# A change to a kernel

A Trainium2 kernel in raw Bass. Each change is traced through the code before it is run; then its result is given, and at the end why.

## The inputs

From the reference program:

~~~python
kernel_name = 'mk_prb_d1_jaxref_r8_c9dc63'
_drawn_inputs = setup_inputs
def setup_inputs(seed: int=0):
    np.random.seed(seed)
    _w = jnp.asarray
    def _L0_attn_setup():
        import jax, jax.numpy as jnp
        import numpy as np
        HEADS = 16
        SCALE = 8.0
        EPS = 1e-12
        def _l2norm(t):
            n = jnp.sqrt(jnp.sum(t * t, axis=-1, keepdims=True))
            return t / jnp.maximum(n, EPS)
        key = jax.random.key(seed)
        k0, k1, k2, k3, k4 = jax.random.split(key, 5)
        b, n, d = (1, 512, 128)
        w_scale = 1.0 / np.sqrt(d)
        return {'x': jax.random.normal(k0, (b, n, d), dtype=jnp.float32), 'Wq': jax.random.normal(k1, (d, d), dtype=jnp.float32) * w_scale, 'Wk': jax.random.normal(k2, (d, d), dtype=jnp.float32) * w_scale, 'Wv': jax.random.normal(k3, (d, d), dtype=jnp.float32) * w_scale, 'Wo': jax.random.normal(k4, (d, d), dtype=jnp.float32) * w_scale}
    _L0_attn_in = _L0_attn_setup()
    def _L0_ffn_setup():
        import jax, jax.numpy as jnp
        import numpy as np
        B, S, H, M, E, K = (4, 256, 128, 512, 8, 2)
        key = jax.random.key(seed)
        ks = jax.random.split(key, 6)
        x = jax.random.normal(ks[0], (B, S, H), dtype=jnp.float32)
        Wr = jax.random.normal(ks[1], (E, H), dtype=jnp.float32) * (1.0 / np.sqrt(H))
        W1 = jax.random.normal(ks[2], (E, M, H), dtype=jnp.float32) * np.sqrt(2.0 / (H + M))
        b1 = jax.random.normal(ks[3], (E, M), dtype=jnp.float32) * 1e-06
        W2 = jax.random.normal(ks[4], (E, H, M), dtype=jnp.float32) * np.sqrt(2.0 / (H + M))
        b2 = jax.random.normal(ks[5], (E, H), dtype=jnp.float32) * 1e-06
        return {'x': x, 'Wr': Wr, 'W1': W1, 'b1': b1, 'W2': W2, 'b2': b2}
    _L0_ffn_in = _L0_ffn_setup()
    _d = {'L0_attn_x': _L0_attn_in['x'], 'L0_attn_Wq': _L0_attn_in['Wq'], 'L0_attn_Wk': _L0_attn_in['Wk'], 'L0_attn_Wv': _L0_attn_in['Wv'], 'L0_attn_Wo': _L0_attn_in['Wo'], 'L0_ffn_Wr': _L0_ffn_in['Wr'], 'L0_ffn_W1': _L0_ffn_in['W1'], 'L0_ffn_b1': _L0_ffn_in['b1'], 'L0_ffn_W2': _L0_ffn_in['W2'], 'L0_ffn_b2': _L0_ffn_in['b2']}
    _x0 = _d['L0_attn_x']
    _d['L0_attn_x'] = jax.random.normal(jax.random.fold_in(jax.random.key(seed), 1), (16, 512, 128), dtype=_x0.dtype)
    del _x0
    return _d
def setup_inputs(seed=0):
    import zlib
    import numpy as np
    out = dict(_drawn_inputs(seed))
    spreads = {}
    factors = {}
    for name, (base, spread) in spreads.items():
        noise = np.random.default_rng([zlib.crc32(name.encode()), seed]).standard_normal(out[name].shape)
        drawn = base * np.exp(spread * noise) if base else spread * noise
        out[name] = jnp.asarray(drawn.astype(out[name].dtype))
    for name, factor in factors.items():
        out[name] = (out[name] * factor).astype(out[name].dtype)
    return out
~~~

## The kernel

This version passes the check below. Parts that the changes do not touch are left out, as marked.

~~~python
from contextlib import ExitStack
import concourse.bass as bass
from concourse import mybir
P = 128
ALU = mybir.AluOpType
ACT = mybir.ActivationFunctionType
AX = mybir.AxisListType
F32 = mybir.dt.float32
F16 = mybir.dt.float16
I32 = mybir.dt.int32
def build(nc, x, Wq, Wk, Wv, Wo, Wr, W1, b1, W2_, b2, out):
    NB, N, D = x.shape
    E, M, _ = W1.shape
    H, DH = 16, D // 16
    TB = N // P
    T = NB * TB
    QH, NQ = 4, H // 4
    MC = M // P
    TOPK = 2
    FJ = 2
    FT = FJ * P
    FSH = FT.bit_length() - 1
# ... lines 23 to 28 stand in the diff
    WV0, WEND = E + 2 * D, E + 3 * D
    B1C, W2C, B2C = M, M + MC, 2 * M + MC
    WX = B2C + D
    ST = 4 * TB
# ... lines 33 to 35 left out
    PARTS = [(0, 0, P, P, N - P), (0, 0, 0, 0, P), (1, 1, P, P, N - P), (3, 1, 0, 3 * P, P), (2, 4, 0, 2 * P, 2 * P)]
    KEPT = [0, 2, 1, 3, 4]
    VW = 2 * DH + 2
    with ExitStack() as ctx:
        def sb(name, shape, dt=F32):
            return ctx.enter_context(nc.sbuf_tensor(name, shape, dt))
        def sem(name):
            return ctx.enter_context(nc.semaphore(name))
        def sems(names):
            return [sem(n) for n in names.split()]
# ... lines 46 to 49 left out
        xn_rows = dram("xn_rows", [NB, N, D])
        xn_cols = dram("xn_cols", [NB, D, N])
        slot_x = dram("slot_x", [SLOTS + E * FT, D])
        slot_y = dram("slot_y", [SLOTS, D])
        identf = sb("identf", [P, P])
        identh = sb("identh", [P, P], F16)
        before = sb("before", [P, P], F16)
        ones = sb("ones", [P, P], F16)
# ... lines 58 to 65 stand in the diff
        wexp = sb("wexp", [P, E, WX])
        b1n = sb("b1n", [E * MC, P])
        acc = sb("acc", [P, T, D])
        xs = sb("xs", [P, 2, 2, TB, D])
# ... lines 70 to 75 left out
        logits = sb("logits", [P, T, E])
        norms = sb("norms", [P, T, NQK])
        totals = xs[:, 0, 0].rearrange("p t d -> p (t d)").bitcast(F16)[:, 0:T * E].rearrange("p (c n) -> p c n", n=P)
# ... lines 79 to 83 left out
        hot = sb("hot", [P, TOPK, T, E])
        both = sb("both", [P, T, E], F16)
        spent = sb("spent", [P, ST, E])
        mark = sb("mark", [P, ST, E])
        top = sb("top", [P, TOPK, ST])
# ... lines 89 to 99 stand in the diff
        xt = sb("xt", [P, N])
        rnb = sb("rnb", [P, TB, NQK])
        qn = sb("qn", [P, NQK, DH])
        dup = sb("dup", [P, TB, 2, H, 4 * DH], F16)
        qks = sb("qks", [P, 2, 2, NQ, N], F16)
# ... lines 105 to 107 left out
        turn = sb("turn", [P, 3 * N])
        osb = turn[:, 0:N]
        on = turn[:, N:2 * N].rearrange("p (t d) -> p t d", t=TB)
        ot = turn[:, 2 * N:3 * N]
        later = turn[:, 0:T * E * T * E // P // 2].bitcast(F16).rearrange("p (c t e) -> p c t e", t=T, e=E)
# ... lines 113 to 126 stand in the diff
        psum = ctx.enter_context(nc.psum_tensor("psum", [P, 8, 512], F32))
        score = [psum[:, 2 * s:2 * s + 2, :].rearrange("p a b -> p (a b)") for s in range(2)]
        ps_o, ps_pa, ps_pc = psum[:, 4, :], psum[:, 5, :], psum[:, 7, :]
        made, zero_made = sems("made zero_made")
        w_in, wv_in, acc_in, b1_in, b2_in, wn_in = sems("w_in wv_in acc_in b1_in b2_in wn_in")
        rows_out = pair("rows_out")
        xs_in, cols_out = [pair("xs_in0"), pair("xs_in1")], [pair("cols_out0"), pair("cols_out1")]
        stats, mv_ready, std_ready, rstd_ready, xn_ready = sems("stats mv_ready std_ready rstd_ready xn_ready")
        tr_done, xts_ready, joint_done, sq_ready, ss_ready = sems("tr_done xts_ready joint_done sq_ready ss_ready")
        norms_ready, zeroed, padded, halves, sel, selected = sems("norms_ready zeroed padded halves sel selected")
        wtr_done, wt_ready, btr_done, bt_ready = sems("wtr_done wt_ready btr_done bt_ready")
        r_step, counted, totals_read, placed = sems("r_step counted totals_read placed")
# ... lines 139 to 144 stand in the diff
        scored, exp_done, masked, masked2 = sems("scored exp_done masked masked2")
        v_ready, pv_done, o_evac, otr_done = sems("v_ready pv_done o_evac otr_done")
        rs_done, norm_done, ontr_done, ot_ready = sems("rs_done norm_done ontr_done ot_ready")
        outp_done, added, idx_ready, combined, stored = sems("outp_done added idx_ready combined stored")
        rows_in, moved, xg_in, y_out = pair("rows_in"), pair("moved"), pair("xg_in"), pair("y_out")
        xgtr_done, xgt_ready, w1_ready, w2_ready, hid_done = sems("xgtr_done xgt_ready w1_ready w2_ready hid_done")
        gelu_done, y_done, ys_ready = sems("gelu_done y_done ys_ready")
        block = ctx.enter_context(nc.Block())
        def some(count):
            return not isinstance(count, int) or count > 0
        def counted_by(eng, count):
            return count if isinstance(count, int) else eng.to_reg(count)
        def known(i, value):
            return isinstance(i, int) and i == value
        def at(i, n=1):
            return slice(i, i + n) if isinstance(i, int) else bass.ds(i, n)
        def batch_rows(t, b):
            return t.rearrange("b (t p) d -> p (b t) d", p=P)[:, at(TB * b, TB), :]
# ... lines 163 to 174 left out
        def attention(eng, body, between):
            for b in range(3):
                body(b, b % 2)
            with eng.Fori(1, HALF // 2 - 1) as i:
                body(2 * i + 1, 1)
                body(2 * i + 2, 0)
            body(HALF - 1, 1)
            between()
            body(HALF, 0, second=True)
            with eng.Fori(HALF // 2, NB // 2 - 2) as i:
                body(2 * i + 1, 1, second=True)
                body(2 * i + 2, 0, second=True)
            body(NB - 3, 1, second=True)
            body(NB - 2, 0, second=True)
            body(NB - 1, 1, second=True, last=True)
        def expert_tiles(eng, step):
            for k in range(4):
                step(k, k % 2)
            with eng.Fori(2, FFN_TILES // 2 - 1) as i:
                step(2 * i, 0)
                step(2 * i + 1, 1)
            for k in range(2 * (FFN_TILES // 2 - 1), FFN_TILES):
                step(k, k % 2)
        @block.sync
        def _(sp):
# ... lines 200 to 218 left out
            def step(i, par, j):
                if not known(i, 0):
                    store(i - 1, 1 - par)
                load_weights(i)
                if not (known(i, NB // 2 - 2) or known(i, NB // 2 - 1)):
                    load_x(i + 2, par)
# ... lines 225 to 240 left out
            b2_all = b2.rearrange("e d -> (e d)").rearrange("(a e d) -> a e d", a=1, e=E).broadcast_to([P, E, D])
            sp.dma_start(wexp[:, :, B2C:WX], b2_all).then_inc(b2_in, 16)
            sp.wait_ge(zero_made, 1)
            spare = slot_x.rearrange("(u p) d -> p u d", p=P)[:, TOPK * T:SLOTS // P, :]
            nothing = zeros[:].rearrange("p (a d) -> p a d", a=1).broadcast_to([P, SLOTS // P - TOPK * T, D])
            sp.dma_start(spare, nothing).then_inc(zeroed, 16)
            for s in range(2):
# ... lines 248 to 260 stand in the diff
                sp.wait_ge(made, 1)
                sp.wait_ge(dup_done, tiles)
                if some(b - 1):
                    sp.wait_ge(scored, units)
                sp.wait_ge(made, 1)
# ... lines 266 to 271 left out
            for e in range(E):
                k = sp.value_load(last_i[0:1, e:e + 1], min_val=0, max_val=FFN_TILES + E - 1)
                nothing = zeros[:].rearrange("p (a d) -> p a d", a=1).broadcast_to([P, FJ, D])
                sp.dma_start(tile_rows(slot_x, k), nothing).then_inc(padded, 16)
            def load_acc(first, tiles):
# ... lines 277 to 300 stand in the diff
                sp.dma_start(xg[:, s], tile_rows(slot_x, k)).then_inc(xg_in[s], 16)
            def store_tile(k, s):
                sp.wait_ge(ys_ready, k + 1)
# ... lines 304 to 313 stand in the diff
                        store_tile(k - 1, 1 - s)
                    if known(k, 3):
# ... lines 316 to 328 stand in the diff
            pool.memset(zeros[:], 0.0).then_inc(zero_made, 1)
            pool.memset(identf[:], 1.0)
            pool.memset(identh[:], 1.0)
            pool.memset(before[:], 1.0)
# ... lines 333 to 339 stand in the diff
                pool.affine_select(out=m[:], in_=m[:], compare_op=ALU.is_equal, fill=0.0, base=0,
                                   pattern=[[-1, P]], channel_multiplier=1)
            pool.affine_select(out=before[:], in_=before[:], compare_op=ALU.is_gt, fill=0.0, base=0,
                               pattern=[[1, P]], channel_multiplier=-1)
# ... lines 344 to 350 stand in the diff
            for c in range(T * E // P):
                same = residue[:].rearrange("p (a e) -> p a e", a=1).broadcast_to([P, T, E])
                ins = pool.affine_select(out=later[:, c], in_=same, compare_op=ALU.is_gt, fill=0.0, base=-P * c,
                                         pattern=[[E, T], [1, E]], channel_multiplier=-1)
            ins.then_inc(later_ready, 1)
            def sum_squares(i):
                for s in range(2):
                    b = 2 * i + s
                    src = sq[:, s].rearrange("p t (h d) -> p t h d", d=DH)
                    count = counted_by(pool, TB * (b + 1))
                    pool.wait_ge(made, 1)
                    pool.wait_ge(sq_ready, count)
                    if some(b):
                        count = counted_by(pool, b)
                        pool.wait_ge(ss_ready, count)
                    pool.tensor_tensor(half_sums, src[:, :, :, 0:4], src[:, :, :, 4:8], ALU.add).then_inc(halves, 1)
# ... lines 367 to 372 left out
                    pool.tensor_tensor(sums[:, s], quarter_sums[:, :, :, 0], quarter_sums[:, :, :, 1], ALU.add)\
                        .then_inc(ss_ready, 1)
            def step(i, par, j):
                if not known(i, 0):
# ... lines 377 to 406 stand in the diff
                pool.wait_ge(exp_done, count)
            def mask_inner(n, w, u):
                exps_done(UN * n + u + 1)
                p = prob[:, w % 2, KEPT[u], :].rearrange("p (r a c) -> p r a c", r=2, c=P)[:, :, 0:2]
                pool.affine_select(out=p, in_=p, compare_op=ALU.is_ge, fill=0.0, base=0,
                                   pattern=[[0, 2], [0, 2], [1, P]], channel_multiplier=-1).then_inc(masked, 1)
            def mask_first(n, w):
                exps_done(UN * n + 3)
                p = prob[:, w % 2, 0:2, :].rearrange("p u (r c) -> p (u r) c", r=2)[:, :, 0:P]
                pool.affine_select(out=p, in_=p, compare_op=ALU.is_ge, fill=0.0, base=0,
                                   pattern=[[0, QH], [1, P]], channel_multiplier=-1).then_inc(masked, 1)
            def body(b, par, second=False, last=False):
                if known(b, HALF):
                    for s in range(2):
                        pool.wait_ge(y_out[s], 16 * ((FFN_TILES + 1 - s) // 2))
                for w in range(NQ):
                    n = NQ * b + w
                    for half in range(2):
# ... lines 425 to 428 left out
                            mask_inner(n, w, 3)
                        slot = 2 * w + half
# ... lines 431 to 442 stand in the diff
                for s in range(2):
                    act.wait_ge(mv_ready, 2 * i + s + 1)
# ... lines 445 to 459 left out
            def step(i, par, j):
                for s in range(2):
                    act.wait_ge(tr_done, 2 * i + s + 1)
                    if some(16 * j):
                        act.wait_ge(cols_out[par][s], 16 * j)
                        act.wait_ge(joint_done, TB * (2 * i + s - 3))
                    act.copy(xts[:, par, s], psum[:, s, :]).then_inc(xts_ready, 1)
                if not known(i, 0):
                    squares(i - 1, 0)
                if not known(i, NB // 2 - 1):
                    deviation(i + 1)
                if not known(i, 0):
                    squares(i - 1, 1)
                if not (known(i, 0) or known(i, 1)):
                    roots(i - 2)
                for k in range(2):
                    act.wait_ge(wtr_done, 2 * i + k + 1)
                    w = wexp[:, at(i), k * W2C:k * W2C + M]
                    act.copy(w, psum[:, 6 + k, :].rearrange("p (a m) -> p a m", a=1)).then_inc(wt_ready, 1)
# ... lines 479 to 510 left out
            def between():
                copy_o(2 * HALF - 1)
                act.wait_ge(selected, T // ST)
                act.activation(gapx[:, 0, :], gap[:], ACT.Exp).then_inc(gap_exp, 1)
                expert_tiles(act, gelus)
# ... lines 516 to 518 left out
        def _(pe):
# ... lines 520 to 529 left out
            def step(i, par, j):
                for s in range(2):
                    pe.wait_ge(xn_ready, 2 * i + s + 1)
                    if some(2 * i + s - 1):
                        pe.wait_ge(xts_ready, 2 * i + s - 1)
                    for t in range(TB):
                        mm = pe.transpose(psum[:, s, t * P:(t + 1) * P], xns[:, s, t, :], identf[:])
                    mm.then_inc(tr_done, 1)
                if known(i, 1):
                    pe.wait_ge(w_in, 48)
                if not known(i, 0):
                    joint(i - 1, 1 - par)
                pe.wait_ge(wn_in, 32 * (i + 1))
                if some(2 * i):
                    pe.wait_ge(wt_ready, 2 * i)
                for c in range(MC):
                    mm = pe.transpose(psum[:, 6, c * P:(c + 1) * P], w1n[:, c, :], identf[:])
                mm.then_inc(wtr_done, 1)
                for c in range(MC):
                    mm = pe.transpose(psum[:, 7, c * P:(c + 1) * P], w2n[:, c * P:(c + 1) * P], identf[:])
                mm.then_inc(wtr_done, 1)
# ... lines 551 to 614 left out
            def turn_on(b):
                pe.wait_ge(norm_done, 2 * (b + 1))
                for t in range(TB):
                    mm = pe.transpose(ps_pc[:, t * P:(t + 1) * P], on[:, t, :], identf[:])
                mm.then_inc(ontr_done, 1)
            def out_project(b, projected):
                pe.wait_ge(ot_ready, b + 1)
                pe.wait_ge(proj_evac, projected)
                for t in range(TB):
                    mm = pe.matmul(ps_pa[:, t * D:(t + 1) * D], ot[:, t * P:(t + 1) * P], wo[:],
# ... lines 625 to 631 left out
            pe.wait_ge(sq_ready, T)
# ... lines 633 to 637 left out
            pe.wait_ge(selected, T // ST)
            flat_both = both[:].rearrange("p t e -> p (t e)")
            for c in range(T * E // P):
                mm = pe.matmul(ps_o[:, c * P:(c + 1) * P], flat_both[:, c * P:(c + 1) * P], ones[:],
                               start=True, stop=True)
            mm.then_inc(counted, 1)
# ... lines 644 to 650 stand in the diff
                mm = pe.matmul(ps_pc, totals[:, c, :], later[:, c].rearrange("p t e -> p (t e)"),
                               start=False, stop=(c == T * E // P - 1))
            mm.then_inc(placed, 1)
            pe.wait_ge(bt_ready, 1)
            pe.wait_ge(v_ready, 1)
            def body(b, par, second=False, last=False):
                if known(b, HALF):
                    pe.wait_ge(gelu_done, MC * FFN_TILES)
                    pe.wait_ge(ys_ready, FFN_TILES)
                for w in range(NQ):
# ... lines 661 to 663 left out
                    if w == 1 and not known(b, 0):
# ... lines 665 to 667 left out
                    elif w == 3:
                        if some(2 * b):
# ... lines 670 to 676 stand in the diff
                            pe.wait_ge(v_ready, b + 1)
                            if known(b, 0):
# ... lines 679 to 701 left out
            def between():
# ... lines 703 to 736 left out
                def step(k, s):
                    if not isinstance(k, int) or k + 1 < FFN_TILES:
                        turn_x(k + 1, 1 - s)
                    hidden(k, s)
                    if not known(k, 0):
                        outputs(k - 1, 1 - s)
# ... lines 743 to 752 left out
        def _(dve):
# ... lines 754 to 821 left out
            def step(i, par, j):
                normalise(i, par)
                if not known(i, NB // 2 - 1):
                    statistics(i + 1, 1 - par, j + par)
                if known(i, 3):
                    dve.wait_ge(made, 3)
                if par == 1 and not known(i, 1):
                    select(j - 1, 0)
                if par == 0 and not (known(i, 0) or known(i, 2)):
                    select(j - 2, 1)
# ... lines 832 to 839 left out
            def next_step():
                nonlocal steps
                steps += 1
                return steps
# ... lines 844 to 892 left out
            dve.tensor_copy(totals.rearrange("p c n -> p (c n)"), ps_o).then_inc(totals_read, 1)
            for t in range(2, TB):
# ... lines 895 to 935 stand in the diff
                with nc.allow_low_precision(reason="one number that isn't zero, and whole"):
                    dve.tensor_reduce(slots[:, :, c], mine, AX.X, ALU.add).then_inc(r_step, 1)
                dve.wait_ge(r_step, next_step())
# ... lines 939 to 952 stand in the diff
                dve.tensor_tensor(p, p, causal[:].rearrange("p (a c) -> p a c", a=1).broadcast_to([P, QH, P]), ALU.mult)\
                    .then_inc(masked2, 1)
            def divide(k, half):
                dve.wait_ge(otr_done, k + 1)
                o = ps_pc.rearrange("p (t c x) -> p t c x", t=TB, c=QH)
# ... lines 958 to 962 left out
                dve.tensor_tensor(to, o[:, :, :, 0:VW].rearrange("p t c (j y) -> p t c j y", j=2)[:, :, :, :, 0:DH],
                                  rs[:].rearrange("p t c (j a) -> p t c j a", a=1).broadcast_to([P, TB, QH, 2, DH]),
                                  ALU.mult).then_inc(norm_done, 1)
            def add_attention(b, combines):
                dve.wait_ge(outp_done, b + 1)
                if some(combines):
                    dve.wait_ge(combined, combines)
                if known(b, 0):
# ... lines 971 to 990 stand in the diff
                        mask2(n - 1, (w - 1) % NQ)
                    if w == 0:
                        if not known(b, 0):
                            copy_v(b)
                        if not last:
                            prepare(b + 1, 0)
                            prepare(b + 1, 1)
                    elif w == 1:
                        if not known(b, 0):
                            divide(2 * b - 1, 1)
                        if not known(b, 0):
# ... lines 1002 to 1004 left out
                            dve.tensor_copy(ot, ps_pc).then_inc(ot_ready, 1)
                        if not last:
                            prepare(b + 1, 2)
                    elif w == 2:
                        if not last:
                            prepare(b + 1, 3)
                    else:
                        if some(b):
# ... lines 1013 to 1021 stand in the diff
                dve.tensor_scalar(gapx[:, 1], gapx[:, 0], 1.0, None, ALU.add).then_inc(r_step, 1)
                dve.wait_ge(r_step, next_step())
                dve.reciprocal(gate[:, 0], gapx[:, 1]).then_inc(r_step, 1)
                dve.wait_ge(r_step, next_step())
                dve.tensor_tensor(gate[:, 1], gate[:, 0], gapx[:, 0], ALU.mult).then_inc(r_step, 1)
                dve.wait_ge(r_step, next_step())
# ... lines 1028 to 1030 left out
                dve.wait_ge(pv_done, NQ * HALF - 1)
                def copy_w1(k, s):
# ... lines 1033 to 1036 left out
                    dve.tensor_copy(ws[:, s:s + 1, 0:W2C], wexp[:, at(e), 0:W2C]).then_inc(w1_ready, 1)
# ... lines 1038 to 1043 left out
                def copy_x(k, s):
# ... lines 1045 to 1047 left out
                    dve.tensor_copy(xgt[:, s, :], psum[:, 4 + s, 0:FT]).then_inc(xgt_ready, 1)
                def copy_y(k, s):
                    dve.wait_ge(y_done, k + 1)
                    if some(8 * (k - s)):
                        dve.wait_ge(y_out[s], 8 * (k - s))
# ... lines 1053 to 1058 left out
                def step(k, s):
                    more = not isinstance(k, int) or k + 1 < FFN_TILES
                    if more:
                        e = copy_w1(k + 1, 1 - s)
                        copy_x(k + 1, 1 - s)
                    if not known(k, 0):
# ... lines 1065 to 1082 stand in the diff
    import numpy as _np
    import concourse.bacc as _bacc
    from concourse.bass_utils import run_bass_kernel_spmd as _run
# ... lines 1086 to 1096 left out
~~~

## The check

Each version is built for the chip and then run in the instruction-level simulator with its race detector on. The run must end, and the outputs must be finite and agree with the reference within bounds. A version can fail by a data race, a semaphore race, a deadlock, NaN or inf, wrong values, a read of memory that it has not written, or a refusal by the build. The simulator fills memory that was never written with NaN and refuses most reads of bytes that still belong to an earlier tile. The race detector takes semaphore waits and drains, with what follows from them, as order. Queue order serves between TensorE's matmuls and transposes, except in the row-tile case below; on another engine it does not order a compute instruction's write after an earlier compute instruction's read, whatever the distance. It also counts as data races, when nothing orders them, two engines on one PSUM bank and 32-partition quadrant, reads included; two matmuls from different row tiles of one tiling mode into one bank and quadrant; and two Pool instructions in which different Q7 cores both read or both write the same 16 partitions, the cores being counted from each operand's start partition. A wait on an engine's compute instruction covers its earlier compute instructions. Most reads of SBUF or PSUM bytes last written under another tensor's name are refused, padding included.

## Change 1, to the kernel above

~~~diff
--- before.py
+++ after.py
@@ -23,6 +23,10 @@
     FFN_TILES = (TOPK * NB * N + E * (FT - 1)) // FT
     SLOTS = FFN_TILES * FT
     HALF = NB // 2
+    EARLY = (TOPK * HALF * N - E * (FT - 1) + FT - 1) // FT
+    COVER = (TOPK * HALF * N + E * (FT - 1)) // FT
+    BACK0 = COVER + 7
+    MOVES = TB * TOPK
     SCALE, NORM_EPS, LN_EPS = 8.0, 1e-12, 1e-5
     UP = 64.0
     NQK = 2 * H
@@ -58,8 +62,7 @@
         causal = sb("causal", [P, P])
         zeros = sb("zeros", [P, D])
         back = sb("back", [P, E])
-        starts = sb("starts", [P, FFN_TILES])
-        consti = sb("consti", [P, E + FFN_TILES], I32)
+        consti = sb("consti", [P, E + 1], I32)
         residue = sb("residue", [P, E], F16)
         wall = sb("wall", [P, WEND])
         wo = sb("wo", [P, D])
@@ -89,11 +92,20 @@
         rank = sb("rank", [P, TOPK, ST])
         gap = sb("gap", [P, T])
         gapx = sb("gapx", [P, 2, T])
-        cnt = sb("cnt", [P, 5, 2 * E])
-        cnti = sb("cnti", [P, 2, E], I32)
+        cnt = sb("cnt", [P, 5, 3, 2 * E])
+        cnti = sb("cnti", [P, 3, E], I32)
+        counts = sb("counts", [P, 2, E])
+        upto = sb("upto", [P, 4, E])
+        ends = sb("ends", [P, 3, E])
+        begins = sb("begins", [P, 3, E])
+        jumps = sb("jumps", [P, 2, E])
+        tile_at = sb("tile_at", [P, 1])
+        weight = sb("weight", [P, 3 * E])
+        past = sb("past", [P, 3 * E])
+        expert = sb("expert", [P, 1])
+        pick = sb("pick", [P, P], F16)
         slots = sb("slots", [P, T, TOPK], I32)
         gate = sb("gate", [P, TOPK, T])
-        tile_f = sb("tile_f", [P, 2, FFN_TILES])
         tile_i = sb("tile_i", [P, FFN_TILES], I32)
         lastf = sb("lastf", [P, 4, E])
         last_i = sb("last_i", [P, E], I32)
@@ -113,14 +125,16 @@
         idx = sb("idx", [P, 2, TB, TOPK], I32)
         rows = sb("rows", [P, 2, TOPK, TB, D])
         mine = rows[:, 0, 1].rearrange("p t (u e) -> p (t u) e", e=E)
+        over = rows[:, 0, 0].rearrange("p t (u e) -> p (t u) e", e=E)
         place = rows[:, 1, 1].rearrange("p t (u e) -> p (t u) e", e=E)
         flat_rows = rows[:].rearrange("p a c t d -> p (a c t d)")
         half_sums = flat_rows[:, 0:512].rearrange("p (t h d) -> p t h d", t=TB, h=NQK)
         quarter_sums = flat_rows[:, 512:768].rearrange("p (t h d) -> p t h d", t=TB, h=NQK)
         sums = flat_rows[:, 1024:1280].rearrange("p (s t h) -> p s t h", s=2, t=TB)
-        xg = flat_rows[:, 0:2 * FT].rearrange("p (s j d) -> p s j d", s=2, j=FJ)
-        xgt = flat_rows[:, 2 * FT:4 * FT].rearrange("p (s n) -> p s n", s=2)
-        ys = flat_rows[:, 4 * FT:6 * FT].rearrange("p (s j d) -> p s j d", s=2, j=FJ)
+        flat_xs = xs[:].rearrange("p a s t d -> p (a s t d)")
+        xg = flat_xs[:, 0:2 * FT].rearrange("p (s j d) -> p s j d", s=2, j=FJ)
+        xgt = flat_xs[:, 2 * FT:4 * FT].rearrange("p (s n) -> p s n", s=2)
+        ys = flat_xs[:, 4 * FT:6 * FT].rearrange("p (s j d) -> p s j d", s=2, j=FJ)
         hs = flat_prob[:, 0:2 * MC * FT].rearrange("p (s c n) -> p s c n", s=2, c=MC)
         ws = flat_prob[:, 2 * MC * FT:2 * MC * FT + 2 * WX].rearrange("p (s w) -> p s w", s=2)
         assert 2 * MC * FT + 2 * WX <= UN * UW and D == P and NB * TB * E == 512
@@ -139,6 +153,7 @@
         lasts_ready, routed = sems("lasts_ready routed")
         residue_ready, later_ready = sems("residue_ready later_ready")
         gap_exp, = sems("gap_exp")
+        pick_ready, picked, plan_ready = sems("pick_ready picked plan_ready")
         xt_in, proj_done, rn_done, qn_done, proj_evac = sems("xt_in proj_done rn_done qn_done proj_evac")
         hi_done, dup_done = sems("hi_done dup_done")
         qk_turned = [sem(f"qk_turned{t}") for t in range(TB)]
@@ -248,13 +263,13 @@
                 for par in range(2):
                     sp.wait_ge(cols_out[par][s], 16 * (NB // 4))
                 sp.wait_ge(rows_out[s], 16 * (NB // 2))
-            def load_rows(b, j):
-                if some(16 * TB * TOPK * b):
-                    sp.wait_ge(moved[j], 16 * TB * TOPK * b)
-                sp.dma_start(rows[:, j, 0], batch_rows(xn_rows, 2 * b + j)).then_inc(rows_in[j], 16)
+            def load_rows(m, j):
+                if some(8 * MOVES * (m - j)):
+                    sp.wait_ge(moved[j], 8 * MOVES * (m - j))
+                sp.dma_start(rows[:, j, 0], batch_rows(xn_rows, m)).then_inc(rows_in[j], 16)
             sp.wait_ge(norms_ready, NB)
             load_rows(0, 0)
-            load_rows(0, 1)
+            load_rows(1, 1)
             load_xt(1)
             def turn_qk(b, t, par):
                 tiles, units = counted_by(sp, TB * b + t + 1), counted_by(sp, UN * NQ * (b - 1))
@@ -277,24 +292,27 @@
                 acc_rows = x.rearrange("b (t p) d -> p (b t) d", p=P)
                 sp.dma_start(acc[:, first:first + tiles, :], acc_rows[:, first:first + tiles, :]).then_inc(acc_in, 16)
             load_acc(0, T // 2)
+            def store_out(m):
+                sp.wait_ge(added, m + 1)
+                sp.dma_start(batch_rows(out, m), acc[:, at(TB * m, TB), :]).then_inc(stored, 16)
             def body(b, par, second=False, last=False):
-                if second and not known(b, HALF):
-                    count = counted_by(sp, 2 * TB * TOPK * (b - HALF))
-                    sp.wait_ge(made, 1)
-                    sp.wait_ge(combined, count)
-                    sp.wait_ge(added, b - 1)
-                    k = 2 * (b - HALF - 1)
-                    sp.dma_start(batch_rows(out, k), acc[:, at(TB * k, TB), :]).then_inc(stored, 16)
-                    sp.dma_start(batch_rows(out, k + 1), acc[:, at(TB * (k + 1), TB), :]).then_inc(stored, 16)
                 if not last:
                     for t in range(TB):
                         turn_qk(b + 1, t, 1 - par)
                 if not (last or known(b, HALF - 1)):
                     if not known(b, NB - 2):
                         load_xt(b + 2)
-                    if not second:
-                        load_rows(b + 1, 0)
-                        load_rows(b + 1, 1)
+                if not second:
+                    if not known(b, 0):
+                        load_rows(b + 1, 1 - par)
+                else:
+                    if not known(b, HALF):
+                        count = counted_by(sp, MOVES * (b - 1))
+                        sp.wait_ge(made, 1)
+                        sp.wait_ge(combined, count)
+                        store_out(b - HALF - 1)
+                        if not known(b, HALF + 1):
+                            store_out(b - 2)
             def load_tile(k, s):
                 if some(k - 1):
                     sp.wait_ge(xgtr_done, k - 1)
@@ -304,10 +322,14 @@
                 sp.dma_start(tile_rows(slot_y, k), ys[:, s]).then_inc(y_out[s], 16)
             def between():
                 for j in range(2):
-                    sp.wait_ge(moved[j], 16 * TB * TOPK * HALF)
+                    sp.wait_ge(moved[j], 8 * MOVES * HALF)
                 for k in range(3):
                     load_tile(k, k % 2)
+                load_rows(HALF + 1, 1)
                 def step(k, s):
+                    if isinstance(k, int) and k + 3 == EARLY:
+                        for j in range(2):
+                            sp.wait_ge(moved[j], 8 * MOVES * NB)
                     if not isinstance(k, int) or k + 3 < FFN_TILES:
                         load_tile(k + 3, 1 - s)
                     if not known(k, 0):
@@ -316,13 +338,21 @@
                         load_xt(HALF + 1)
                     if isinstance(k, int) and k < 4:
                         load_acc(T // 2 + T // 8 * k, T // 8)
-                expert_tiles(sp, step)
+                    if isinstance(k, int) and k % 3 == 1 and HALF + 1 + k // 3 < NB and k > 3:
+                        load_rows(HALF + 1 + k // 3, (HALF + 1 + k // 3) % 2)
+                for k in range(2 * ((EARLY - 1) // 2)):
+                    step(k, k % 2)
+                with sp.Fori((EARLY - 1) // 2, FFN_TILES // 2 - 1) as i:
+                    step(2 * i, 0)
+                    step(2 * i + 1, 1)
+                for k in range(2 * (FFN_TILES // 2 - 1), FFN_TILES):
+                    step(k, k % 2)
                 store_tile(FFN_TILES - 1, (FFN_TILES - 1) % 2)
             attention(sp, body, between)
-            sp.wait_ge(combined, 2 * TB * TOPK * (NB - HALF))
-            sp.wait_ge(added, NB)
-            for k in (NB - 2, NB - 1):
-                sp.dma_start(batch_rows(out, k), acc[:, at(TB * k, TB), :]).then_inc(stored, 16)
+            sp.wait_ge(combined, MOVES * NB)
+            store_out(HALF - 1)
+            store_out(NB - 2)
+            store_out(NB - 1)
             sp.wait_ge(stored, 16 * NB)
         @block.gpsimd
         def _(pool):
@@ -333,7 +363,9 @@
             pool.memset(causal[:], 1.0)
             pool.memset(v[:], 0.0)
             pool.iota(consti[:, 0:E], pattern=[[-1, E]], base=E, channel_multiplier=0)
-            pool.iota(consti[:, E:], pattern=[[FT, FFN_TILES]], base=0, channel_multiplier=0)
+            pool.iota(consti[:, E:], pattern=[[1, 1]], base=0, channel_multiplier=FT)
+            pool.memset(upto[:], 0.0)
+            pool.memset(weight[:], 1.0)
             pool.memset(ones[:], 1.0).then_inc(made, 1)
             pool.wait_ge(made, 1)
             for m in (identf, identh):
@@ -344,7 +376,10 @@
             pool.affine_select(out=causal[:], in_=causal[:], compare_op=ALU.is_ge, fill=0.0, base=0,
                                pattern=[[1, P]], channel_multiplier=-1).then_inc(made, 1)
             pool.tensor_copy(back[:], consti[:, 0:E])
-            pool.tensor_copy(starts[:], consti[:, E:])
+            pool.tensor_copy(tile_at[:], consti[:, E:])
+            pool.memset(weight[:, E - 1:E], 1.0 - E)
+            pool.memset(weight[:, 2 * E - 1:2 * E], 1.0 - E)
+            pool.memset(weight[:, 3 * E - 1:3 * E], 0.0)
             pool.memset(v[:, :, DH:DH + 1], 1.0)
             pool.memset(cnt[:], 0.0).then_inc(made, 1)
             pool.wait_ge(residue_ready, 2)
@@ -377,30 +412,31 @@
                     sum_squares(i - 1)
             stage_a(pool, step)
             sum_squares(NB // 2 - 1)
-            def move(b, j, t, second):
-                if t == 0:
-                    if some(16 * TB * TOPK * b):
-                        pool.wait_ge(moved[j], 16 * TB * TOPK * b)
-                    k = 2 * (b - HALF) + j if second else 2 * b + j
-                    pool.tensor_copy(idx[:, j], slots[:, at(TB * k, TB), :]).then_inc(idx_ready, 1)
-                    count = counted_by(pool, 2 * b + j + 1)
+            def move(m, j, o, back, early=False):
+                if o == 0:
+                    before_it = 8 * MOVES * ((NB + m if back else m) - j)
+                    if some(before_it):
+                        pool.wait_ge(moved[j], before_it)
+                    pool.tensor_copy(idx[:, j], slots[:, at(TB * m, TB), :]).then_inc(idx_ready, 1)
+                    count = counted_by(pool, (NB + m if back else m) + 1)
                     pool.wait_ge(made, 1)
                     pool.wait_ge(idx_ready, count)
-                    if second:
-                        count = counted_by(pool, 2 * TB * TOPK * (b - HALF) + (j - 1) * TB * TOPK)
+                    if back:
+                        count = counted_by(pool, MOVES * (m - 1))
                         pool.wait_ge(made, 1)
                         if some(count):
                             pool.wait_ge(combined, count)
                     else:
-                        count = counted_by(pool, 16 * (b + 1))
+                        count = counted_by(pool, 8 * (m - j) + 16)
                         pool.wait_ge(made, 1)
                         pool.wait_ge(rows_in[j], count)
-                for c in range(TOPK):
-                    where = bass.IndirectOffsetOnAxis(ap=idx[:, j, t, c:c + 1], axis=0)
-                    if second:
-                        pool.indirect_dma_start(rows[:, j, c, t, :], None, slot_y, where).then_inc(moved[j], 16)
-                    else:
-                        pool.indirect_dma_start(slot_x, where, rows[:, j, 0, t, :], None).then_inc(moved[j], 16)
+                t, c = o // TOPK, o % TOPK
+                done = slot_y[0:COVER * FT, :] if early else slot_y
+                where = bass.IndirectOffsetOnAxis(ap=idx[:, j, t, c:c + 1], axis=0)
+                if back:
+                    pool.indirect_dma_start(rows[:, j, c, t, :], None, done, where).then_inc(moved[j], 16)
+                else:
+                    pool.indirect_dma_start(slot_x, where, rows[:, j, 0, t, :], None).then_inc(moved[j], 16)
             def exps_done(count):
                 count = counted_by(pool, count)
                 pool.wait_ge(made, 1)
@@ -431,12 +467,28 @@
                         if known(b, 0) and slot == 3:
                             pool.wait_ge(routed, 1)
                             pool.wait_ge(padded, 16 * E)
-                        order = [0], [1, 2], [3], [4], [5], [6, 7], [], []
+                        order = [0], [1], [2], [3], [4], [5], [6], [7]
                         if known(b, 0):
                             order = [], [], [], [0, 1], [2, 3], [4, 5], [6], [7]
-                        for k in order[slot]:
-                            move(b, k // TB, k % TB, second)
-            attention(pool, body, lambda: None)
+                        if last:
+                            order = [0, 1], [2, 3], [4, 5], [6, 7], [], [], [], []
+                        for o in order[slot]:
+                            move(b, par, o, second)
+            def between():
+                with pool.Fori(HALF // 2, NB // 2) as i:
+                    for j in range(2):
+                        for o in range(MOVES):
+                            move(2 * i + j, j, o, False)
+                for s in range(2):
+                    pool.wait_ge(y_out[s], 16 * ((COVER + 1 - s) // 2))
+                for j in range(2):
+                    for o in range(MOVES):
+                        move(j, j, o, True, early=True)
+                with pool.Fori(1, HALF // 2) as i:
+                    for j in range(2):
+                        for o in range(MOVES):
+                            move(2 * i + j, j, o, True, early=True)
+            attention(pool, body, between)
         @block.scalar
         def _(act):
             def deviation(i):
@@ -644,7 +696,10 @@
             pe.wait_ge(totals_read, 1)
             pe.wait_ge(later_ready, 1)
             for c in range(T * E // P):
-                mm = pe.matmul(ps_o[:, 0:E], totals[:, c, :], residue[:], start=(c == 0), stop=(c == T * E // P - 1))
+                mm = pe.matmul(ps_o[:, E:2 * E], totals[:, c, :], residue[:], start=(c == 0), stop=(c == T * E // P - 1))
+            for c in range(T * E // P // 2):
+                mm = pe.matmul(ps_o[:, 0:E], totals[:, c, :], residue[:], start=(c == 0),
+                               stop=(c == T * E // P // 2 - 1))
             mm.then_inc(counted, 1)
             pe.matmul(ps_pc, before[:], flat_both, start=True, stop=False)
             for c in range(T * E // P):
@@ -670,7 +725,13 @@
                             pe.wait_ge(norm_done, 2 * b)
                         if some(b):
                             pe.wait_ge(ot_ready, b)
+                        else:
+                            pe.wait_ge(plan_ready, 1)
                         turn_o(2 * b)
+                    if known(b, 0) and w == 1:
+                        pe.wait_ge(pick_ready, 1)
+                        pe.matmul(ps_pc[:, 0:FFN_TILES], pick[:], identh[:, 0:FFN_TILES], start=True, stop=True)\
+                            .then_inc(picked, 1)
                     scores(b, par, w, 1)
                     if weighs:
                         if w == 1:
@@ -895,41 +956,56 @@
                 prepare(0, t)
             copy_v(0)
             dve.wait_ge(counted, 2)
-            rows_of = cnt[:, 0, 0:E]
-            dve.tensor_copy(rows_of, ps_o[:, 0:E]).then_inc(r_step, 1)
-            dve.wait_ge(r_step, next_step())
-            dve.tensor_scalar(cnti[:, 0], rows_of, float(FT - 1), None, ALU.add).then_inc(r_step, 1)
-            dve.wait_ge(r_step, next_step())
-            dve.tensor_scalar(cnti[:, 1], cnti[:, 0], FSH, FSH, ALU.logical_shift_right, ALU.logical_shift_left)\
-                .then_inc(r_step, 1)
-            dve.wait_ge(r_step, next_step())
-            dve.tensor_copy(cnt[:, 1, E:], cnti[:, 1]).then_inc(r_step, 1)
-            dve.wait_ge(r_step, next_step())
+            def stepped(ins):
+                ins.then_inc(r_step, 1)
+                dve.wait_ge(r_step, next_step())
+            stepped(dve.tensor_copy(counts[:], ps_o[:, 0:2 * E].rearrange("p (c e) -> p c e", c=2)))
+            dve.tensor_copy(cnti[:, 0], counts[:, 0])
+            stepped(dve.tensor_scalar(cnti[:, 1:3], counts[:], float(FT - 1), None, ALU.add))
+            stepped(dve.tensor_scalar(cnti[:], cnti[:], FSH, FSH, ALU.logical_shift_right, ALU.logical_shift_left))
+            stepped(dve.tensor_copy(upto[:, 1:4], cnti[:]))
+            sizes = cnt[:, 1, :, E:]
+            stepped(dve.tensor_tensor(sizes, upto[:, 1:4], upto[:, 0:3], ALU.subtract))
             level, shift = 1, 1
             while shift < E:
-                dve.tensor_tensor(cnt[:, level + 1, E:], cnt[:, level, E:], cnt[:, level, E - shift:2 * E - shift],
-                                  ALU.add).then_inc(r_step, 1)
-                dve.wait_ge(r_step, next_step())
+                stepped(dve.tensor_tensor(cnt[:, level + 1, :, E:], cnt[:, level, :, E:],
+                                          cnt[:, level, :, E - shift:2 * E - shift], ALU.add))
                 level, shift = level + 1, 2 * shift
-            ends = cnt[:, level, E:]
-            dve.tensor_tensor(cnt[:, 0, E:], ends, cnt[:, 1, E:], ALU.subtract).then_inc(r_step, 1)
-            dve.wait_ge(r_step, next_step())
-            dve.tensor_scalar(lastf[:, 0], ends, 1.0 / FT, -1.0, ALU.mult, ALU.add).then_inc(r_step, 1)
-            dve.tensor_scalar(lastf[:, 1], rows_of, 0.0, None, ALU.is_gt).then_inc(r_step, 1)
-            dve.wait_ge(r_step, next_step())
-            dve.tensor_tensor(lastf[:, 2], lastf[:, 0], back[:], ALU.add).then_inc(r_step, 1)
-            next_step()
-            dve.wait_ge(r_step, next_step())
-            dve.scalar_tensor_tensor(out=lastf[:, 3], in0=lastf[:, 2], scalar=-float(FFN_TILES + E), in1=lastf[:, 1],
-                                     op0=ALU.add, op1=ALU.mult).then_inc(r_step, 1)
-            dve.wait_ge(r_step, next_step())
+            running = cnt[:, level, :, E:]
+            whole, part = running[:, 0, E - 1:E], running[:, 1, E - 1:E]
+            dve.tensor_copy(ends[:, 0], running[:, 0])
+            dve.tensor_scalar(ends[:, 1], running[:, 1], whole, None, ALU.add)
+            stepped(dve.tensor_scalar(ends[:, 2], running[:, 2], whole, part, ALU.add, ALU.add))
+            dve.tensor_tensor(begins[:], ends[:], sizes, ALU.subtract)
+            dve.tensor_scalar(lastf[:, 1], counts[:, 1], 0.0, None, ALU.is_gt)
+            dve.tensor_scalar(mark[:, 0, :], sizes[:, 1], 0.0, None, ALU.is_gt)
+            dve.tensor_scalar(mark[:, 1, :], sizes[:, 2], 0.0, None, ALU.is_gt)
+            stepped(dve.tensor_tensor(lastf[:, 0], ends[:, 1], ends[:, 0], ALU.subtract))
+            dve.tensor_tensor(begins[:], begins[:], upto[:, 0:3], ALU.subtract)
+            stepped(dve.tensor_tensor(lastf[:, 0], lastf[:, 0], mark[:, 0, :], ALU.mult))
+            dve.tensor_tensor(jumps[:], begins[:, 1:3], begins[:, 0:2], ALU.subtract)
+            stepped(dve.tensor_tensor(lastf[:, 0], lastf[:, 0], ends[:, 0], ALU.add))
+            stepped(dve.tensor_tensor(lastf[:, 2], ends[:, 2], lastf[:, 0], ALU.subtract))
+            stepped(dve.tensor_tensor(lastf[:, 2], lastf[:, 2], mark[:, 1, :], ALU.mult))
+            stepped(dve.tensor_tensor(lastf[:, 0], lastf[:, 0], lastf[:, 2], ALU.add))
+            stepped(dve.tensor_scalar(lastf[:, 0], lastf[:, 0], 1.0 / FT, -1.0, ALU.mult, ALU.add))
+            stepped(dve.tensor_tensor(lastf[:, 2], lastf[:, 0], back[:], ALU.add))
+            stepped(dve.scalar_tensor_tensor(out=lastf[:, 3], in0=lastf[:, 2], scalar=-float(FFN_TILES + E),
+                                             in1=lastf[:, 1], op0=ALU.add, op1=ALU.mult))
             dve.scalar_tensor_tensor(out=last_i[:], in0=lastf[:, 3], scalar=float(FFN_TILES + E), in1=back[:],
                                      op0=ALU.add, op1=ALU.subtract).then_inc(lasts_ready, 1)
             dve.wait_ge(placed, 1)
             dve.wait_ge(norms_ready, NB)
-            base = cnt[:, 0:1, E:].broadcast_to([P, T, E])
-            dve.tensor_tensor(place, ps_pc.rearrange("p (t e) -> p t e", e=E), base, ALU.add).then_inc(r_step, 1)
-            dve.wait_ge(r_step, next_step())
+            for h in range(2):
+                some_tiles = slice(h * T // 2, (h + 1) * T // 2)
+                ranks = ps_pc.rearrange("p (t e) -> p t e", e=E)[:, some_tiles, :]
+                def of_half(ap):
+                    return ap[:, h:h + 1, :].broadcast_to([P, T // 2, E])
+                dve.tensor_tensor(over[:, some_tiles, :], ranks, of_half(upto[:, 1:3]), ALU.is_ge)
+                stepped(dve.tensor_tensor(place[:, some_tiles, :], ranks, of_half(begins), ALU.add))
+                stepped(dve.tensor_tensor(over[:, some_tiles, :], over[:, some_tiles, :], of_half(jumps), ALU.mult))
+                stepped(dve.tensor_tensor(place[:, some_tiles, :], place[:, some_tiles, :], over[:, some_tiles, :],
+                                          ALU.add))
             for c in range(TOPK):
                 dve.tensor_tensor(mine, hot[:, c], place, ALU.mult).then_inc(r_step, 1)
                 dve.wait_ge(r_step, next_step())
@@ -939,14 +1015,13 @@
             dve.memset(ps_o, 0.0).then_inc(r_step, 1)
             dve.wait_ge(r_step, next_step())
             dve.sem_inc(routed, 1)
-            dve.tensor_scalar(tile_f[:, 0], starts[:], ends[:, 0:1], None, ALU.is_ge).then_inc(r_step, 1)
-            dve.wait_ge(r_step, next_step())
-            for e in range(1, E - 1):
-                dve.scalar_tensor_tensor(out=tile_f[:, e % 2], in0=starts[:], scalar=ends[:, e:e + 1],
-                                         in1=tile_f[:, (e - 1) % 2], op0=ALU.is_ge, op1=ALU.add).then_inc(r_step, 1)
-                dve.wait_ge(r_step, next_step())
-            dve.tensor_copy(tile_i[:], tile_f[:, (E - 2) % 2]).then_inc(r_step, 1)
-            dve.wait_ge(r_step, next_step())
+            stepped(dve.tensor_scalar(past[:], ends[:].rearrange("p c e -> p (c e)"), tile_at[:], None, ALU.is_le))
+            stepped(dve.tensor_tensor(past[:], past[:], weight[:], ALU.mult))
+            stepped(dve.tensor_reduce(expert[:], past[:], AX.X, ALU.add))
+            dve.tensor_scalar(pick[:], ones[:], expert[:], None, ALU.mult).then_inc(pick_ready, 1)
+            def write_plan():
+                dve.wait_ge(picked, 1)
+                dve.tensor_copy(tile_i[:], ps_pc[:, 0:FFN_TILES]).then_inc(plan_ready, 1)
             def mask2(n, q):
                 dve.wait_ge(exp_done, UN * (n + 1))
                 p = prob[:, q % 2, QH, :].rearrange("p (g c) -> p g c", g=QH)[:, :, 0:P]
@@ -971,20 +1046,22 @@
                     dve.wait_ge(acc_in, 16)
                 a = acc[:, at(TB * b, TB), :]
                 dve.tensor_tensor(a, ps_pa.rearrange("p (t d) -> p t d", t=TB), a, ALU.add).then_inc(added, 1)
-            def combine(b, j, adds):
-                k = 2 * (b - HALF) + j
-                dve.wait_ge(moved[j], 16 * TB * TOPK * (b + 1))
-                dve.wait_ge(added, adds)
-                for c in range(TOPK):
-                    if some(TB * TOPK * k + TB * c):
-                        dve.wait_ge(combined, TB * TOPK * k + TB * c)
-                    for t in range(TB):
-                        a = acc[:, at(TB * k + t), :]
-                        r = rows[:, j, c, t:t + 1, :]
-                        dve.scalar_tensor_tensor(out=a, in0=r, scalar=gate[:, c, at(TB * k + t)], in1=a,
-                                                 op0=ALU.mult, op1=ALU.add).then_inc(combined, 1)
+            def combine(m, j, part):
+                for o in part:
+                    c, t = o // TB, o % TB
+                    if o == part[0]:
+                        count = counted_by(dve, 8 * MOVES * (NB + m - j) + 16 * MOVES)
+                        dve.wait_ge(made, 1)
+                        dve.wait_ge(moved[j], count)
+                    if c:
+                        count = counted_by(dve, MOVES * m + o - TB + 1)
+                        dve.wait_ge(made, 1)
+                        dve.wait_ge(combined, count)
+                    a = acc[:, at(TB * m + t), :]
+                    r = rows[:, j, c, t:t + 1, :]
+                    dve.scalar_tensor_tensor(out=a, in0=r, scalar=gate[:, c, at(TB * m + t)], in1=a,
+                                             op0=ALU.mult, op1=ALU.add).then_inc(combined, 1)
             def body(b, par, second=False, last=False):
-                each = TB * TOPK
                 for w in range(NQ):
                     n = NQ * b + w
                     if not (w == 0 and (known(b, 0) or known(b, HALF))):
@@ -1013,9 +1090,13 @@
                             dve.wait_ge(ontr_done, b)
                         divide(2 * b, 0)
                         if not known(b, 0):
-                            add_attention(b - 1, each * (2 * (b - HALF) + 1) if second else 0)
-                    if second and w >= 2 and not (last and w == 3):
-                        combine(b, w - 2, b - 1 if w == 2 else b)
+                            add_attention(b - 1, MOVES * b if second else 0)
+                    if second and not known(b, HALF) and w in (1, 2):
+                        combine(b - 1, 1 - par, range(MOVES // 2 * (w - 1), MOVES // 2 * w))
+                    if last and w == 3:
+                        combine(b, par, range(MOVES))
+                    if known(b, 0) and w == 1:
+                        write_plan()
             def between():
                 mask2(NQ * HALF - 1, NQ - 1)
                 dve.wait_ge(gap_exp, 1)
@@ -1065,18 +1146,28 @@
                         copy_y(k - 1, 1 - s)
                     if more:
                         copy_w2(k + 1, 1 - s, e)
-                expert_tiles(dve, step)
+                for k in range(4):
+                    step(k, k % 2)
+                with dve.Fori(2, BACK0 // 2) as i:
+                    step(2 * i, 0)
+                    step(2 * i + 1, 1)
+                dve.wait_ge(added, HALF - 1)
+                with dve.Fori(0, HALF // 2) as i:
+                    for h in range(6):
+                        step(BACK0 + 6 * i + h, h % 2)
+                        combine(2 * i + h // 3, h // 3, [(0, 1, 2), (3, 4, 5), (6, 7)][h % 3])
+                for k in range(BACK0 + 3 * HALF, FFN_TILES):
+                    step(k, k % 2)
                 copy_y(FFN_TILES - 1, (FFN_TILES - 1) % 2)
                 dve.wait_ge(acc_in, 16 * 5)
             attention(dve, body, between)
             n = NQ * NB
             mask2(n - 1, NQ - 1)
-            combine(NB - 1, 1, NB - 1)
             divide(2 * NB - 1, 1)
             dve.wait_ge(ontr_done, NB)
             dve.wait_ge(outp_done, NB - 1)
             dve.tensor_copy(ot, ps_pc).then_inc(ot_ready, 1)
-            add_attention(NB - 1, 2 * TB * TOPK * HALF)
+            add_attention(NB - 1, MOVES * NB)
 _INS = ["L0_attn_x", "L0_attn_Wq", "L0_attn_Wk", "L0_attn_Wv", "L0_attn_Wo", "L0_ffn_Wr", "L0_ffn_W1", "L0_ffn_b1",
         "L0_ffn_W2", "L0_ffn_b2"]
 def kernel(**inputs):
~~~

### Trace

1. Diff inventory.
   - Constants: `EARLY`, `COVER`, `BACK0`, `MOVES`.
   - Buffers: `starts` and `tile_f` removed. `cnt` and `cnti` gain a segment axis. New `counts, upto, ends, begins, jumps, tile_at, weight, past, expert, pick`.
   - Views: new `over` on `rows[:, 0, 0]`. `xg/xgt/ys` move from `rows` to `xs`.
   - Semaphores: `pick_ready, picked, plan_ready`.
   - SP: `load_rows(m, j)` per batch, `store_out`, tile loads gated at `EARLY`.
   - Pool: new constants, `move(m, j, o, back, early)`, and a `between` that finishes the forward moves and starts the returns.
   - PE: two count groups in `ps_o`, and a `pick` matmul into `ps_pc`.
   - DVE: three-segment routing, `write_plan`, `combine` per batch, combines inside the expert loop.

2. Constants. NB=16, N=512, TB=4, T=64, E=8, FT=256 and HALF=8.
   - FFN_TILES = 18424//256 = 71.
   - EARLY = 6407//256 = 25, COVER = 10232//256 = 39, BACK0 = 46, MOVES = 8.
   - DVE expert steps: 0..3, then 4..45 by `Fori(2, 23)`, then 46..69 as 46+6i+h for i=0..3, then 70. Each tile is met once, and 46 is even, so slot `h%2` matches.
   - SP steps: 0..23, 24..67 by `Fori(12, 34)`, then 68..70. The test `k + 3 == EARLY` fires at the integer k=22. Closed.

3. Are tiles 0..24 filled by the first eight batches alone? Whole tiles hold at least 8192-2040=6152 rows, rounded up to 6400, which is 25 tiles. Tile 25 is loaded only after `moved[j]` reaches 8*8*16=1024. Each j gets 8 batches of 8 DMAs of 16, also 1024. Closed by that wait. The part segment ends at or before 10232/256, so 39 tiles cover the first half's rows, which agrees with COVER.

4. Counts on PE. The first group writes `ps_o[:, E:2 * E]` over 4 chunks. The second writes `ps_o[:, 0:E]` over 2 chunks, which is 32 t values, the first half. Does the second `start=True` harm the first? The Trainium skill (PSUM page) says the first matmul of a group clears bits and not data, and the first group is already complete. Both results stand, and `counted` rides on the later matmul. Closed.

5. Segment arithmetic on DVE.
   - `cnti[:, 0]` = c0 and `cnti[:, 1:3]` = (c0+255, ctot+255). After the shifts: floor(c0), ceil(c0), ceil(ctot), in rows.
   - `upto[:, 0]` stays the Pool memset's zero, made before the first `made` increment, and DVE has passed `dve.wait_ge(made, 3)`.
   - `sizes` are the three differences. The scan uses shifts 1, 2, 4 over levels 1..4 of 5, with zero padding from the `cnt` memset.
   - Each `stepped` increments once and waits once. Un-incremented instructions such as `dve.tensor_copy(ends[:, 0], running[:, 0])` are covered by the next stepped one. The old extra `next_step()` went with its extra increment, so the count agrees.
   - `lastf[:, 0]` selects ends0, ends1 or ends2 by the two `mark` rows, giving each expert's final tile. Closed.

6. Place formula. For h=0, `over` is rank >= floor(c0), and place = rank + begins0 + over*(begins1-begins0), with `upto` already subtracted. For h=1 the threshold is ceil(c0) with segments 1 and 2. The values are right, provided `over` keeps its bytes between the `is_ge`, the multiply and the last add.

7. Who else touches the bytes of `over`? The view is
   `over = rows[:, 0, 0].rearrange("p t (u e) -> p (t u) e", e=E)`,
   4*128 = 512 fp32 per partition, flat elements 0..511 of `rows`. The neighbours `mine` (`rows[:, 0, 1]`) and `place` (`rows[:, 1, 1]`) sit in index c=1. On SP:
   `sp.wait_ge(norms_ready, NB)` then `load_rows(0, 0)`, which runs
   `sp.dma_start(rows[:, j, 0], batch_rows(xn_rows, m)).then_inc(rows_in[j], 16)`.
   With m=0, j=0 the target is `rows[:, 0, 0]`, the same 512 elements in all partitions. `some(8 * MOVES * 0)` is false, so no `moved` wait precedes it.

8. Is the DMA ordered before the DVE accesses? DVE passes `dve.wait_ge(placed, 1)` and `dve.wait_ge(norms_ready, NB)`, then writes `over[:, some_tiles, :]`. The load's own increment is on `rows_in[0]`, which Pool awaits in `move`. The printed DVE lines have no wait on it. `placed` comes from PE, after `counted`, `totals_read` and `later_ready`, and none of these depends on `rows_in`.

9. Is the DMA ordered after the DVE accesses? SP would need a wait on something DVE signals after the last add, such as `routed`, before `load_rows(0, 0)`. That call is the line directly after the `norms_ready` wait, and `norms_ready` at NB is the same event DVE itself waits for before the routing writes. The `last_i` loads stand later in SP's program, and Pool's `routed` wait comes later still, guarding the indirect moves and not this load. Neither direction is ordered, so DVE's write and reads of `over` race with the DMA's write of `rows[:, 0, 0]`.

10. The consequence also runs both ways. If the load lands between `is_ge` and the multiply, slots are computed from normalised rows. If `over` is written after the load, batch 0's normalised rows are lost, and Pool then scatters 0/1 and jump values to `slot_x`. The second batch's load goes to `rows[:, 1, 0]` and meets neither `over` nor `place`.

11. Plan matmul. `pick` is `ones` times `expert`, so `pick[:]` against `identh[:, 0:71]` gives expert[n] on every partition. `tile_at` is 256p. Weights are +1 per passed end, but -7 at each of the first two segments' last ends, so the index restarts at 0, and 0 at the third segment's last end. `pick_ready` orders it before `picked`, and `turn_o(0)` waits `plan_ready` before reusing `ps_pc`. Closed.

12. Aliases on `xs`. `xg/xgt/ys` take 6*256=1536 of 2048 elements. The last earlier use of those bytes is `totals`, read by PE before `placed`, long before `between`. Closed.

13. Returns. Pool's early back moves wait `y_out[s]` at 16*((39+1-s)//2), 320 and 304, for tiles 0..38, and `slot_y[0:COVER * FT]` confines the read. Combine for m=0, j=0 waits `moved[0]` at 64*16+128 = 1152, one batch past 1024. Combine for m=1 agrees through `m - j`. The back gather for m=2 waits `combined` at 8, after batch 0's combine frees slot 0. Closed.

14. Weighing. The arithmetic, loop ranges and semaphore totals checked hold. The fault is the `over` view laid on the bytes that `load_rows(0, 0)` fills: both sides start from `norms_ready` and nothing orders them, on any schedule. Wrong slots or lost rows would be a later effect of the same fault. The race detector should report the `rows[:, 0, 0]` DMA against DVE's routing first.

Verdict before the run: it fails with a data race (chance of passing: 4 in 100).

### Result

The version failed with a data race.

~~~text
RaceCondition: Single-core race (core 0)
WRITE(rows) without proper synchronization with prior op WRITE(rows) that updates rows_in0 to 16, but this WRITE only waited on rows_in0 >= 0. The prior op is SDMA packets on HWDGE queue of SP (qSPDynamicHW) engines 0,1,2,3,4,5,6,7,8,9,10,11,12,13,14,15 (#73 on engine 0).
Prior Instruction I-192 :  SP DMACopy wait:S[norms_ready]>=16 out=[dt.float32@rows_set:[[2048, 128], [128, 4], [1, 128]]] in=[dt.float32@xn_rows_set:[[128, 128], [16384, 4], [1, 128]]] queue=qSPDynamicHW mode=Copy oob_is_err=True cce_op=AluOpType.bypass single_packet=False ant_dge_precooked=True  update:S[rows_in0]+=16
Current Instruction I-8056 : DVE TensorTensor wait:S[norms_ready]>=16 out=[dt.float32@rows_set:[[2048, 128], [1, 256]]] in=[dt.float32@psum_set+3584:[[4096, 128], [1, 256]], dt.float32@upto_set+8:[[32, 128], [0, 32], [1, 8]]] op=AluOpType.is_ge 
~~~

## Trying a fix

Steps 7 to 9 found it: I-192 is `load_rows(0, 0)` writing `rows[:, 0, 0]`, I-8056 the first `is_ge` into `over`; both wait only for `norms_ready` 16, DVE for `rows_in0` 0. `over` needs bytes without a load; those of `mine` are idle until `place` is final.

~~~diff
--- before.py
+++ after.py
@@ -126,5 +126,5 @@
         rows = sb("rows", [P, 2, TOPK, TB, D])
         mine = rows[:, 0, 1].rearrange("p t (u e) -> p (t u) e", e=E)
-        over = rows[:, 0, 0].rearrange("p t (u e) -> p (t u) e", e=E)
+        over = rows[:, 0, 1].rearrange("p t (u e) -> p (t u) e", e=E)
         place = rows[:, 1, 1].rearrange("p t (u e) -> p (t u) e", e=E)
         flat_rows = rows[:].rearrange("p a c t d -> p (a c t d)")
~~~

The opening loads fill only `rows[:, 0, 0]` and `rows[:, 1, 0]`. `quarter_sums` is finished before `norms_ready` reaches 16, and the last add that reads `over` is `stepped` before `mine` is written. No count or space total changes. The remaining risk is a fault hidden behind this one: early tile loads beside scatters into the whole of `slot_x`, or early gathers beside later `slot_y` stores. That leaves a pass likely but not sure. Chance of passing: 71 in 100.

The patched version failed with a semaphore race.

~~~text
SemaphoreRace: SP (I-10208) waits for semaphore $177 stored >= 256, which can be met by SP (I-961) (incremented it to 176), SP (I-963) (incremented it to 192), SP (I-967) (incremented it to 208), SP (I-969) (incremented it to 224), SP (I-972) (incremented it to 240), SP (I-974) (incremented it to 256) and also by SP (I-963) (incremented it to 192), SP (I-967) (incremented it to 208), SP (I-969) (incremented it to 224), SP (I-972) (incremented it to 240), SP (I-974) (incremented it to 256), SP (I-976) (incremented it to 272): on hardware the wait may pass after either.
~~~

### A second try, on top of the first

The `rows` race no longer shows; a second fault does. I-10208 is SP's last wait, for `stored` at 16 * `NB` = 256, but 17 stores reach 272. `store_out(b - 2)` was meant to be skipped at b = 9. There `attention` runs body inside `Fori`, so b is no integer, `known(b, HALF + 1)` is false and batch 7 is stored. The loop's four bodies issue 8 stores, 13 to 15 issue 6, and the tail 3, `store_out(HALF - 1)` being batch 7 again. Change 1 brought both lines. Sixteen stores are needed. At b = 9 the waits ask for `combined` 64 and `added` 8, which cover batch 7 entirely, so the tail's copy is the one to drop, together with the guard that never holds. Dropping it also removes the second write of the same rows of `out`.

~~~diff
--- before.py
+++ after.py
@@ -312,6 +312,5 @@
                         sp.wait_ge(combined, count)
                         store_out(b - HALF - 1)
-                        if not known(b, HALF + 1):
-                            store_out(b - 2)
+                        store_out(b - 2)
             def load_tile(k, s):
                 if some(k - 1):
@@ -351,5 +350,4 @@
             attention(sp, body, between)
             sp.wait_ge(combined, MOVES * NB)
-            store_out(HALF - 1)
             store_out(NB - 2)
             store_out(NB - 1)
~~~

The bodies of b = 9 to 15 now store batches 0 to 6 and 7 to 13, and the tail stores 14 and 15: sixteen stores, each batch once, so 256 needs every increment. The `combined` and `added` waits in front of each store stay. Removing the guard changes no issued instruction. What remains is a wrong value or another fault that this wait hid; the run has already reached SP's last wait, so this weighs little. Chance of passing: 88 in 100.

The patched version passed the check.

The passing run bears out both patches together; the first run had shown only that the `rows` race no longer stopped the check. The patched version was not run on a chip. Both faults are cured, and no overlap or part of the change is given up: batch 7 is still stored at b = 9. That `quarter_sums` ends before `norms_ready` reaches 16 rests partly on left-out lines.

## Why change 1 failed

The Trainium skill's DMA page decides the first fault: only the full completion count shows that a load has landed. Before the change the routing scratch, `mine` and `place`, lay in index 1 of the third axis of `rows`, which the opening loads do not touch. In the patched version `over` shares the bytes of `mine`, whose first write comes after the last `stepped` read of `over`.

The second fault has its own rule. Where every increment is a DMA's 16 and the count is not yet known to be met, a wait for at least a count is safe against an increment that it does not count only if that increment is ordered after the wait or after the increments it counts. SP's stores finish independently, so one extra store lets the last wait pass with another still in flight. Before the change the loop and the tail stored each batch once, sixteen in all.

A chip could be harmed by the first fault too. A load that lands first has batch 0's rows overwritten before Pool scatters them to `slot_x`. A load that lands amid the routing can corrupt the slot numbers, or lose the part of the rows that a later `is_ge` overwrites. Only a load that lands after the last `over` read is harmless. Which of these occurs was not run.

The trace in hindsight. The forecast of a data race was right, and steps 7 to 9 decided it. One detail of step 10 is false: every `is_ge` result is multiplied by a jump, a multiple of 256, so `over` ends with zeros and jump values, and no 1 is left for Pool to scatter. The trace did not recount the new `store_out` calls, so step 14's confidence in the semaphore totals did not reach `stored`; that fault showed once the first was gone. The recounts agree: 71, 25, 39 and 46 for the constants, `y_out` waits of 320 and 304, and 1024 + 128 = 1152 for the first combine. Step 12 rests partly on left-out lines, since other uses of `xs` are not all printed.

To carry over. When a change adds a scratch view over a buffer that a DMA also fills, find the DMAs into those bytes. Each must either be issued after the last scratch access, or have completed and had its data read before the scratch is written; otherwise the scratch needs other bytes. A wait on the completion semaphore alone removes the race but still lets the scratch overwrite loaded data that is needed. A semaphore that both sides wait on as their common start orders neither against the other. Where a loop is split into static and `Fori` bodies, check which of them a `known` test can recognise, and recount the increments against the final wait.
